# A change to a kernel

A Trainium2 kernel in raw Bass. Each change is traced through the code before it is run; then its result is given, and at the end why.

## The inputs

From the reference program:

~~~python
kernel_name = 'mk_gnn_preln_d4_gnn_r8_c46b52'
~~~

The reference program's inputs, by name, type and shape:

~~~text
x: float32 [12500, 64]
src: int32 [212500]
dst: int32 [212500]
edge_attr_16: float32 [212500, 16]
edge_attr_2: float32 [212500, 2]
edge_attr_32: float32 [212500, 32]
L0_gnn_weights: float32 [2, 25, 64, 64]
L0_gnn_roots: float32 [2, 64, 64]
L0_gnn_biases: float32 [2, 64]
L0_gnn_final_w: float32 [64, 192]
L0_gnn_final_b: float32 [64]
L2_gnn_mW1: float32 [160, 128]
L2_gnn_mb1: float32 [128]
L2_gnn_mW2: float32 [128, 64]
L2_gnn_mb2: float32 [64]
L2_gnn_uW1: float32 [128, 128]
L2_gnn_ub1: float32 [128]
L2_gnn_uW2: float32 [128, 64]
L2_gnn_ub2: float32 [64]
L3_gnn_W0: float32 [64, 144]
L3_gnn_b0: float32 [64]
L3_gnn_W1: float32 [64, 144]
L3_gnn_b1: float32 [64]
L3_gnn_W2: float32 [64, 144]
L3_gnn_b2: float32 [64]
L3_gnn_g0: float32 [64]
L3_gnn_be0: float32 [64]
L3_gnn_g1: float32 [64]
L3_gnn_be1: float32 [64]
~~~

## The kernel

This version passes the check below. Parts that the changes do not touch are left out, as marked.

~~~python
import concourse.bass as bass
from concourse import mybir
from contextlib import ExitStack
P = 128
F = 64
TILES = 15
CHUNKS = 3
NB_STEP = 9
CELLS = 16
CELL_W = 4 * F
CAT_E = 17
FEAT_E = 32
HID = 128
# ... lines 14 to 18 left out
AX = mybir.AxisListType
# ... lines 20 to 22 left out
        self.groups = -(-edges // (TILES * P))
        self.tiles = self.groups * TILES
        step = P * NB_STEP
        self.rows = -(-(nodes + 1 + P) // step) * step
        self.blocks = self.rows // P
        self.steps = self.blocks // NB_STEP
class Route:
    def __init__(self, name, groups, chunks, chunk_tiles, sem):
        self.name, self.fast = name, name == "fast"
        self.groups, self.chunks, self.chunk_tiles = groups, chunks, chunk_tiles
        self.oh_ready = sem("oh_ready")
        self.chunk_done = sem("chunk_done")
        self.win_staged = sem("win_staged")
        self.slots_staged = sem("slots_staged")
        self.scattered = sem("scattered")
        self.prod_ready = sem("prod_ready")
        self.ea_staged = sem("ea_staged")
        self.ea_scattered = sem("ea_scattered")
        self.oh_turned = sem("oh_turned")
        self.oht_ready = sem("oht_ready")
        self.hid_done = sem("hid_done")
        self.hid_added = sem("hid_added")
        self.hid_ready = sem("hid_ready")
        self.qidx_in = sem("qidx_in")
        self.q_in = sem("q_in")
        self.q_copied = sem("q_copied")
        self.row_staged = sem("row_staged")
        self.row_ready = sem("row_ready")
        self.idx_in = [sem(f"idx_in{c}") for c in range(chunks)]
        self.gathered = [sem(f"gathered{c}") for c in range(chunks)]
        self.ea_in = [sem(f"ea_in{c}") for c in range(chunks)]
        self.ef_in = [sem(f"ef_in{c}") for c in range(chunks)]
class Links:
    def __init__(self, dve, done, step, per_step):
        self.dve, self.done, self.base, self.per_step, self.n = dve, done, step * per_step, per_step, 0
    def __call__(self, instruction):
        self.n += 1
        instruction.then_inc(self.done, 1)
        self.dve.wait_ge(self.done, self.base + self.n)
    def end(self):
        assert self.n == self.per_step, (self.n, self.per_step)
def gnn_program(nc, z, t):
    with ExitStack() as ctx:
        def sb(name, shape, dt=F32):
            return ctx.enter_context(nc.sbuf_tensor(name, shape, dt))
        def dram(name, shape, dt=F32):
            return nc.dram_tensor(name, shape, dt).ap()
        ctx.enter_context(nc.allow_non_contiguous_dma(reason="columns of 128 indices"))
        named = {}
        def sem(name):
            if name not in named:
                named[name] = ctx.enter_context(nc.semaphore(name))
            return named[name]
        t_cell = dram("t_cell", (z.rows * CELLS, CELL_W))
        t_gcn = dram("t_gcn", (z.rows, F))
        t_p = dram("t_p", (z.rows, HID))
        t_q = dram("t_q", (z.rows, HID))
# ... lines 80 to 87 stand in the diff
                  ("sum", t_mp[1], F, dram("acc5", (z.rows, F))),
                  ("sum", t_mp[2], F, dram("acc6", (z.rows, F)))]
        X = sb("X", [P, z.blocks, F])
        H = sb("H", [P, z.blocks, F])
# ... lines 92 to 99 left out
        INVD = sb("INVD", [P, z.blocks])
        DINV = sb("DINV", [P, z.blocks])
# ... lines 102 to 106 left out
        IDENT = sb("IDENT", [P, P])
# ... lines 108 to 113 left out
        STAT = sb("STAT", [P, 4, F])
# ... lines 115 to 118 left out
        MWE = sb("MWE", [FEAT_E, HID])
# ... lines 120 to 122 left out
        UB1 = sb("UB1", [HID, 1])
        UW2 = sb("UW2", [HID, F])
        UB2 = sb("UB2", [P, F])
        WDS = sb("WDS", [2 * F, 3, F])
# ... lines 127 to 138 stand in the diff
        OHT = sb("OHT", [P, TILES // CHUNKS, P])
# ... lines 140 to 160 stand in the diff
        R0 = 3
        per_step = {"turned": (1, 2, 2, 1, 2, 2, 2, 2), "copied": (1, 2, 2, 1, 2, 2, 2, 2),
                    "stage0": (1, 1, 1, 1, 0, 1, 1, 1), "stage1": (0, 1, 1, 0, 1, 1, 1, 1),
# ... lines 164 to 167 left out
        fast = Route("fast", z.groups, CHUNKS, TILES // CHUNKS, sem)
# ... lines 169 to 174 left out
        def per_route(eng, flag, run):
            with eng.If(flag):
                run(fast)
            with eng.Else():
                run(slow)
        def over_groups(eng, route, body):
# ... lines 181 to 192 stand in the diff
            eng.wait_ge(flag_ready, 1)
            return eng.value_load(FLAG[0:1, 0:1], min_val=0, max_val=1)
        @block.sync
        def _(sp):
            loaded, zero_ready, zeroed = sem("loaded"), sem("zero_ready"), sem("zeroed")
# ... lines 198 to 216 left out
            for dst, src in todo:
                sp.dma_start(dst, src).then_inc(loaded, 16)
            sem_loaded_total[0] = 16 * len(todo)
            sp.wait_ge(zero_ready, 1)
            hold(sp)
            n = 0
            for acc, width in [(p[3], p[3].shape[1]) for p in passes] + [(acc_ea, CAT_E)]:
# ... lines 224 to 230 stand in the diff
            sp.dma_start(cell_idx, SLOTF[:, :].bitcast(I32)).then_inc(sem("cell_stored"), 16)
            sp.wait_ge(sem("edges_ready"), 1)
            hold(sp)
            sp.dma_start(X[:, :, :], t["x"].rearrange("(b p) f -> p b f", p=P)).then_inc(sem("x_in"), 16)
            sp.wait_ge(zeroed, 16 * n)
            hold(sp)
            sp.wait_ge(sem("cell_stored"), 16)
            hold(sp)
# ... lines 239 to 257 stand in the diff
                    hold(sp)
# ... lines 259 to 272 stand in the diff
                with sp.Fori(1, z.steps) as k:
                    body(k, False)
            def run_pass(n):
                kind, table, width, acc = passes[n]
                def run(r):
                    base = r.groups * n
                    def body(i, first):
                        for c in range(r.chunks):
                            at = i * (r.chunks * r.chunk_tiles) + c * r.chunk_tiles
                            if not first:
                                sp.wait_ge(r.gathered[c], 16 * r.chunk_tiles * (base + i))
                                hold(sp)
                            src = cell_idx if kind == "spline" else t["src"]
                            sp.dma_start(IDX[:, c, 0:r.chunk_tiles], src[:, bass.ds(at, r.chunk_tiles)]
                                         ).then_inc(r.idx_in[c], 16)
                            if n == 0 or kind == "mlp":
                                if not first:
                                    sp.wait_ge(r.chunk_done, r.chunks * (base + i - 1) + c + 1)
                                    hold(sp)
                            if n == 0:
                                sp.dma_start(EA[:, c, 0:r.chunk_tiles, :],
                                             t["ea17"][:, bass.ds(at, r.chunk_tiles), :]).then_inc(r.ea_in[c], 16)
                            if kind == "mlp":
                                sp.dma_start(EF[:, c, 0:r.chunk_tiles * P],
                                             t["ef"][:, bass.ds(at * P, r.chunk_tiles * P)]).then_inc(r.ef_in[c], 16)
                                if c == 0:
                                    if not first:
                                        sp.wait_ge(r.q_in, 16 * i)
                                        hold(sp)
                                    sp.dma_start(QIDX[:, :], SLOTI[:, bass.ds(i, 1)]).then_inc(r.qidx_in, 16)
# ... lines 303 to 305 left out
            end_phase("n0", [(sem("n0_cells_stored0"), z.steps * even), (sem("n0_cells_stored1"), z.steps * odd)],
# ... lines 307 to 318 left out
            end_phase("n1", [(sem("n1_cells_stored0"), z.steps * even), (sem("n1_cells_stored1"), z.steps * odd)],
# ... lines 320 to 328 left out
            def n2(k, first):
                load_sums("n2", passes[1][3], k, first)
                store_rows("n2", t_gcn, k, SQ[:, :, :], "rows")
            over_steps(n2)
            end_phase("n2", [(sem("n2_rows_stored"), 16 * z.steps)], z.steps)
            run_pass(2)
# ... lines 335 to 343 stand in the diff
            over_steps(n3)
            end_phase("n3", [(sem("n3_p_stored"), 16 * z.steps), (sem("n3_q_stored"), 16 * z.steps)], z.steps)
# ... lines 346 to 351 left out
            sp.dma_start(t_mp[0].rearrange("(b p) c -> p b c", p=P), H[:, :, :]).then_inc(sem("mp0_stored"), 16)
# ... lines 353 to 367 left out
            sp.dma_start(t["out"].rearrange("(b p) f -> p b f", p=P), X[:, :, :]).then_inc(sem("out_stored"), 16)
# ... lines 369 to 371 left out
        def _(pool):
            ints = sem("ints")
            nc.gpsimd.iota(INT[:, 0:P], pattern=[[1, P]], base=0, channel_multiplier=0).then_inc(ints, 1)
# ... lines 375 to 377 left out
            nc.gpsimd.iota(INT[:, 0:z.blocks], pattern=[[P, z.blocks]], base=0, channel_multiplier=1).then_inc(ints, 1)
# ... lines 379 to 381 left out
            def run_pass(n):
                kind, table, width, acc = passes[n]
                def run(r):
                    base = r.groups * n
                    ct = r.chunk_tiles
                    def scatter(j):
# ... lines 388 to 392 left out
                        to = bass.IndirectOffsetOnAxis(ap=SIDX[:, 0:1], axis=0)
# ... lines 394 to 398 left out
                    def body(i, first):
                        if kind == "mlp":
                            pool.wait_ge(r.qidx_in, 16 * (i + 1))
                            if not first:
                                pool.wait_ge(r.q_copied, i)
                            hold(pool)
                            nc.gpsimd.indirect_dma_start(QG[:, :], None, t_q, bass.IndirectOffsetOnAxis(
                                ap=QIDX[:, 0:1], axis=0)).then_inc(r.q_in, 16)
                        for c in range(r.chunks):
                            pool.wait_ge(r.idx_in[c], 16 * (base + i + 1))
                            if not first:
                                pool.wait_ge(r.chunk_done, r.chunks * (base + i - 1) + c + 1)
                            hold(pool)
                            for j in range(ct):
                                nc.gpsimd.indirect_dma_start(
                                    G[:, c, j * width:(j + 1) * width], None, table,
                                    bass.IndirectOffsetOnAxis(ap=IDX[:, c, j:j + 1], axis=0)
                                ).then_inc(r.gathered[c], 16)
                            if not first and c == min(1, r.chunks - 1):
                                scatter(i - 1)
                    over_groups(pool, r, body)
                    scatter(r.groups - 1)
                    pool.wait_ge(r.scattered, 16 * (base + r.groups))
                    if n == 0:
                        pool.wait_ge(r.ea_scattered, 16 * r.groups)
# ... lines 424 to 429 left out
        def _(pe):
# ... lines 431 to 438 left out
            def turn(ph, k, r, rounds, src, cols, rows=P):
                pe.wait_ge(sem(f"stage{r}"), since(ph, f"stage{r}") + k + 1)
                hold(pe)
                for b in range(NB_STEP):
                    last = nc.tensor.transpose(psT[0:cols, b * P:(b + 1) * P], src[:, b, 0:cols], IDENT[:, :])
                last.then_inc(sem("turned"), 1)
                pe.wait_ge(sem("copied"), since(ph, "copied") + rounds * k + r + 1)
            def cells(ph, k, first):
# ... lines 447 to 456 stand in the diff
            def products(ph, k, what, lhs, rhs, width, per_bank, at=R0):
                for b in range(NB_STEP):
                    col = (at + b // per_bank) * 512 + b % per_bank * width
                    for n, (lh, rh) in enumerate(zip(lhs, rhs)):
                        last = nc.tensor.matmul(PS[:, col:col + width], lh[:, b * P:(b + 1) * P], rh,
                                                start=(n == 0), stop=(n == len(lhs) - 1))
                last.then_inc(sem(f"{ph}_{what}"), 1)
            def over_steps(body):
                body(0, True)
                with pe.Fori(1, z.steps) as k:
                    body(k, False)
            def run_pass(n):
                kind, table, width, acc = passes[n]
                out_w = acc.shape[1]
# ... lines 471 to 500 stand in the diff
                                pe.wait_ge(r.ea_in[c], 16 * (i + 1))
                            if c == 0 and not first:
                                pe.wait_ge(r.win_staged, base + i)
                                if n == 0:
                                    pe.wait_ge(r.ea_staged, i)
                            if n == 0:
# ... lines 507 to 527 stand in the diff
                cells("n0", k, first)
            over_steps(n0)
            pe.wait_ge(phase_done, 1)
            run_pass(0)
            pe.wait_ge(pass_done, 1)
            pe.wait_ge(sem("wk1_in"), 16)
# ... lines 534 to 541 stand in the diff
            over_steps(n1)
            pe.wait_ge(phase_done, 2)
# ... lines 544 to 559 left out
            run_pass(3)
            pe.wait_ge(pass_done, 4)
# ... lines 562 to 568 stand in the diff
                turn("n4", k, 1, 2, ST, P)
                for j in range(NB_STEP // 3):
                    last = nc.tensor.matmul(bank(R0 + j, 3 * P), UW1[:, :], HT[:, j * 3 * P:(j + 1) * 3 * P],
                                            start=True, stop=True)
                last.then_inc(sem("n4_u_ps"), 1)
# ... lines 574 to 592 left out
        def _(act):
            copy = ACT.Copy
            def turned(ph, k, r, rounds, rows, to=HT):
                act.wait_ge(sem("turned"), since(ph, "turned") + rounds * k + r + 1)
                nc.scalar.activation(to[0:rows, :], psT[0:rows, :], copy).then_inc(sem("copied"), 1)
            def root(ph, k):
                act.wait_ge(sem("var"), since(ph, "var") + k + 1)
# ... lines 600 to 610 stand in the diff
                    body(k, False)
            def run_pass(n):
                kind, table, width, acc = passes[n]
# ... lines 614 to 633 stand in the diff
                            if n == 0:
                                act.wait_ge(r.ea_scattered, 16 * i)
                        if n == 0:
# ... lines 637 to 643 stand in the diff
                root("n0", k)
                turned("n0", k, 0, 1, F)
                cells("n0", k)
# ... lines 647 to 651 left out
            nc.scalar.activation(DINV[:, :], INVD[:, :], ACT.Sqrt).then_inc(sem("invroot_ready"), 1)
# ... lines 653 to 667 left out
            act.wait_ge(pass_done, 3)
            def n3(k, first):
# ... lines 670 to 675 stand in the diff
                    last = nc.scalar.activation(TP[:, 2 * j:2 * j + m, :], src[:, :, 0:HID], copy)
                last.then_inc(sem("n3_p_ready"), 1)
                for j in range(-(-NB_STEP // 2)):
                    m = min(2, NB_STEP - 2 * j)
                    src = bank(R0 + j, m * 2 * HID).rearrange("p (b w) -> p b w", w=2 * HID)
                    last = nc.scalar.activation(TQ[:, 2 * j:2 * j + m, :], src[:, :, HID:2 * HID], copy)
                last.then_inc(sem("n3_q_ready"), 1)
# ... lines 683 to 686 left out
            def n4(k, first):
# ... lines 688 to 690 left out
                for j in range(NB_STEP // 3):
                    last = nc.scalar.activation(UT[:, j * 3 * P:(j + 1) * 3 * P], bank(R0 + j, 3 * P), ACT.Relu,
                                                bias=UB1[:, 0:1])
                last.then_inc(sem("n4_u_ready"), 1)
# ... lines 695 to 709 left out
        def _(dve):
# ... lines 711 to 713 left out
            def link(instruction):
                count[0] += 1
                instruction.then_inc(setup, 1)
                dve.wait_ge(setup, count[0])
            def bc(ap, shape):
                return ap.unsqueeze(2).to_broadcast(shape)
            v.memset(MW1[F:F + 1, 0:HID], 0.0).then_inc(sem("weights_zeroed"), 1)
# ... lines 721 to 727 stand in the diff
            link(v.tensor_scalar(MASK[:, :], MASK[:, :], float(z.nodes), None, ALU.is_lt))
            link(v.tensor_scalar(IDENT[:, :], IOTA[:, :], PIDX[:, 0:1], None, ALU.is_equal))
# ... lines 730 to 735 left out
            base = STAT[:, 0:4, :].rearrange("p a f -> p (a f)")[:, 0:z.groups]
# ... lines 737 to 745 left out
            v.tensor_tensor(SMALL[:, 0:1], SMALL[:, 1:2], SMALL[:, 2:3], ALU.add).then_inc(sem("misfits_ready"), 1)
# ... lines 747 to 774 left out
            NF = [P, NB_STEP, F]
# ... lines 776 to 779 left out
            def part(a, k):
                return a[:, bass.ds(k * NB_STEP, NB_STEP)]
            def norm(ph, k, link):
# ... lines 783 to 791 left out
                dve.wait_ge(sem("rstd"), since(ph, "rstd") + k + 1)
                link(v.tensor_scalar(XC[:, :, :], XC[:, :, :], 0.0, None, ALU.max))
# ... lines 794 to 804 stand in the diff
            def finish(ph):
                v.tensor_copy(SMALL[:, 3:4], PIDX[:, :]).then_inc(sem("dve"), 1)
            def run_pass(n):
                kind, table, width, acc = passes[n]
# ... lines 809 to 814 stand in the diff
                            shape = [P, ct, P]
                            if not first:
                                dve.wait_ge(r.chunk_done, r.chunks * (base + i - 1) + c + 1)
                            if r.fast:
                                of, slots = REL, IOTA[:, :]
                            else:
                                hold(dve)
                                v.tensor_copy(ROWS[:, :], SLOTF[:, bass.ds(i, 1)].to_broadcast([P, P])
                                              ).then_inc(r.row_staged, 1)
                                dve.wait_ge(r.row_ready, base + i + 1)
                                of, slots = DSTF, ROW
                            v.tensor_tensor(OH[:, c, 0:ct, :], bc(of[:, bass.ds(at, ct)], shape),
                                            slots.unsqueeze(1).to_broadcast(shape), ALU.is_equal).then_inc(r.oh_ready, 1)
                            if kind == "spline":
                                dve.wait_ge(r.gathered[c], 16 * ct * (base + i + 1))
# ... lines 830 to 840 stand in the diff
                            col = DSTF[:, bass.ds(i, 1)]
                            hold(dve)
                            v.tensor_copy(ROWS[:, :], col.to_broadcast([P, P])).then_inc(sem("tile_staged"), 1)
# ... lines 844 to 849 left out
                            link(v.scalar_tensor_tensor(out=SLOTF[:, bass.ds(i, 1)], in0=SMALL[:, 1:2],
                                                        scalar=SMALL[:, 0:1], in1=col, op0=ALU.mult, op1=ALU.add))
                            hold(dve)
# ... lines 853 to 858 stand in the diff
                norm("n0", k, link)
                stage("n0", k, 0, part(H, k))
                cells("n0", k)
# ... lines 862 to 878 left out
            dlink(v.scalar_tensor_tensor(out=DINV[:, :], in0=S17[:, :, 16], scalar=0.0, in1=DINV[:, :],
                                         op0=ALU.is_gt, op1=ALU.mult))
# ... lines 881 to 894 stand in the diff
                cells("n1", k)
# ... lines 896 to 898 left out
            dve.wait_ge(phase_done, 2)
# ... lines 900 to 906 stand in the diff
                dve.wait_ge(sem("n2_f_ps"), k + 1)
                f = PS[:, 6 * 512:6 * 512 + NB_STEP * F].rearrange("p (b w) -> p b w", w=F)
                link(v.tensor_tensor(part(X, k), part(X, k), f, ALU.add))
# ... lines 910 to 912 left out
                v.tensor_tensor(SQ[:, :, :], part(H, k), bc(part(DINV, k), NF), ALU.mult).then_inc(sem("n2_rows_ready"), 1)
# ... lines 914 to 918 left out
            dve.wait_ge(pass_done, 3)
# ... lines 920 to 926 stand in the diff
                if not first:
                    dve.wait_ge(sem("n3_q_stored"), 16 * k)
                stage("n3", k, 0, part(H, k))
# ... lines 930 to 935 left out
            def n4(k, first):
                link = Links(dve, sem("n4_link"), k, 13)
# ... lines 938 to 945 left out
                v.tensor_tensor(ST[:, :, F:2 * F], agg, XC[:, :, :], ALU.add).then_inc(sem("stage1"), 1)
# ... lines 947 to 954 left out
            for l in range(3):
# ... lines 956 to 959 left out
                def n5(k, first):
                    link = Links(dve, sem(f"{ph}_link"), k, 3 if l < 2 else 4)
# ... lines 962 to 968 stand in the diff
                    m = PS[:, R0 * 512:R0 * 512 + NB_STEP * F].rearrange("p (b w) -> p b w", w=F)
# ... lines 970 to 981 left out
                blink = Links(dve, sem(f"{ph}_bn"), 0, 13)
# ... lines 983 to 992 left out
                v.tensor_reduce(STAT[:, 0, :], D.rearrange(by_f), AX.X, ALU.add).then_inc(sem(f"{ph}_colsum"), 1)
# ... lines 994 to 1002 left out
                v.tensor_scalar(H[:, :, :], H[:, :, :], 0.0, None, ALU.max).then_inc(sem(f"{ph}_normed"), 1)
                blink.n = 13
sem_loaded_total = [0]
def kernel(**inputs):
# ... lines 1007 to 1039 left out
    t = {n: nc.dram_tensor(f"in_{n}", arrays[f"in_{n}"].shape, mybir.dt.from_np(arrays[f"in_{n}"].dtype),
                           kind="ExternalInput").ap() for n in w}
# ... lines 1042 to 1045 left out
~~~

## The check

Each version is built for the chip and then run in the instruction-level simulator with its race detector on. The run must end, and the outputs must be finite and agree with the reference within bounds. A version can fail by a data race, a semaphore race, a deadlock, NaN or inf, wrong values, a read of memory that it has not written, or a refusal by the build. The simulator fills memory that was never written with NaN and refuses most reads of bytes that still belong to an earlier tile. The race detector takes semaphore waits and drains, with what follows from them, as order. Queue order serves between TensorE's matmuls and transposes, except in the row-tile case below; on another engine it does not order a compute instruction's write after an earlier compute instruction's read, whatever the distance. It also counts as data races, when nothing orders them, two engines on one PSUM bank and 32-partition quadrant, reads included; two matmuls from different row tiles of one tiling mode into one bank and quadrant; and two Pool instructions in which different Q7 cores both read or both write the same 16 partitions, the cores being counted from each operand's start partition. A wait on an engine's compute instruction covers its earlier compute instructions. Most reads of SBUF or PSUM bytes last written under another tensor's name are refused, padding included.

## Change 1, to the kernel above

~~~diff
--- before.py
+++ after.py
@@ -80,8 +80,8 @@
         t_mp = [dram(f"t_mp{l}", (z.rows, F)) for l in range(3)]
         cell_idx = dram("cell_idx", (P, z.tiles), I32)
         acc_ea = dram("acc_ea", (z.rows, CAT_E))
-        passes = [("spline", t_cell, CELL_W, dram("acc0", (z.rows, F))),
-                  ("spline", t_cell, CELL_W, dram("acc1", (z.rows, F))),
+        passes = [("spline", t_cell, CELL_W, dram("acc0", (z.rows, CELL_W))),
+                  ("spline", t_cell, CELL_W, dram("acc1", (z.rows, CELL_W))),
                   ("sum", t_gcn, F, dram("acc2", (z.rows, F))),
                   ("mlp", t_p, HID, dram("acc3", (z.rows, HID))),
                   ("sum", t_mp[0], F, dram("acc4", (z.rows, F))),
@@ -127,12 +127,19 @@
         WE = sb("WE", [CAT_E, 3, F])
         GAM = sb("GAM", [P, 2, F])
         BET = sb("BET", [P, 2, F])
-        G = sb("G", [P, CHUNKS, TILES // CHUNKS * CELL_W])
-        OH = sb("OH", [P, CHUNKS, TILES // CHUNKS, P])
+        RING = sb("RING", [P, 2 * CELLS * CELL_W])
+        g_end = TILES * CELL_W
+        oh_end = g_end + TILES * P
+        hs_end = oh_end + TILES * HID
+        G = RING[:, 0:g_end].rearrange("p (c w) -> p c w", c=CHUNKS)
+        OH = RING[:, g_end:oh_end].rearrange("p (c j e) -> p c j e", c=CHUNKS, e=P)
+        HS = RING[:, oh_end:hs_end].rearrange("p (c j e) -> p c j e", c=CHUNKS, e=HID)
+        HSC = RING[:, oh_end:hs_end].rearrange("p (c w) -> p c w", c=CHUNKS)
+        XW = RING[:, :].rearrange("p (n c) -> p n c", n=2)
         IDX = sb("IDX", [P, CHUNKS, TILES // CHUNKS], I32)
         SIDX = sb("SIDX", [P, 1], I32)
         QIDX = sb("QIDX", [P, 1], I32)
-        STG = sb("STG", [P, HID])
+        STG = sb("STG", [P, CELL_W])
         STE = sb("STE", [P, CAT_E])
         EA = sb("EA", [P, CHUNKS, TILES // CHUNKS, CAT_E])
         EF = sb("EF", [FEAT_E, CHUNKS, TILES // CHUNKS * P])
@@ -140,21 +147,21 @@
         QG = sb("QG", [P, HID])
         QW = sb("QW", [P, HID])
         ROWS = sb("ROWS", [P, P])
-        HS = sb("HS", [P, CHUNKS, TILES // CHUNKS, HID])
         ST = sb("ST", [P, NB_STEP, P])
         HT = sb("HT", [P, NB_STEP * P])
-        AG = sb("AG", [P, NB_STEP, HID])
+        AG = sb("AG", [P, NB_STEP * CELL_W])
         XC = sb("XC", [P, NB_STEP, F])
         SQ = sb("SQ", [P, NB_STEP, F])
-        XW = sb("XW", [P, 2, 25 * F])
-        TP = AG
         TQ = ST
+        def sums(width):
+            return AG[:, 0:NB_STEP * width].rearrange("p (b c) -> p b c", c=width)
+        TP = sb("TP", [P, NB_STEP, HID])
         UT = sb("UT", [HID, NB_STEP * P])
         T17 = UT
         PS = ctx.enter_context(nc.psum_tensor("PS", [P, 8 * 512], F32))
         def bank(b, cols, rows=P):
             return PS[0:rows, b * 512:b * 512 + cols]
-        WIN, WINE, ROW = bank(0, HID), bank(1, CAT_E), bank(6, P)
+        WIN, WINE, ROW = bank(0, CELL_W), bank(1, CAT_E), bank(6, P)
         OT = bank(2, TILES // CHUNKS * P)
         HIDP = bank(4, TILES // CHUNKS * P)
         psT = bank(0, NB_STEP * P)
@@ -181,12 +188,20 @@
             body(0, True)
             with eng.Fori(1, route.groups) as i:
                 body(i, False)
+        def corner_pairs(v):
+            row = bank(R0 + v, 5 * F)
+            return bass.AP(row.tensor, row.offset, [row.ap[0], [F, 4], [1, 2 * F]])
+        def halves(b, v):
+            cells = XW[:, b % 2, :].rearrange("p (v u c) -> p v u c", v=4, u=4)
+            upper = [cells[:, v - 1, :, 2 * F:4 * F]] if v > 0 else []
+            lower = [cells[:, v, :, 0:2 * F]] if v < 4 else []
+            return upper + lower
         def free_cells(eng, ph, k, b):
             mine = (NB_STEP + 1) // 2 if b % 2 == 0 else NB_STEP // 2
             before = k * mine + b // 2
             if isinstance(before, int) and before == 0:
                 return
-            eng.wait_ge(sem(f"{ph}_cells_stored{b % 2}"), before * 8 * 16)
+            eng.wait_ge(sem(f"{ph}_cells_stored{b % 2}"), before * 16)
         def hold(eng):
             eng.sem_inc(turn, 1)
         def load_flag(eng):
@@ -224,7 +239,7 @@
                 rows = acc.rearrange("(k p b) c -> p k (b c)", p=P, b=NB_STEP)
                 with sp.Fori(0, z.steps) as k:
                     sp.dma_start(rows[:, bass.ds(k, 1), :].rearrange("p k c -> p (k c)"),
-                                 AG[:, :, :].rearrange("p b c -> p (b c)")[:, 0:NB_STEP * width]).then_inc(zeroed, 16)
+                                 AG[:, 0:NB_STEP * width]).then_inc(zeroed, 16)
                 n += z.steps
             sp.wait_ge(sem("cell_ready"), 1)
             hold(sp)
@@ -239,19 +254,13 @@
             flag = load_flag(sp)
             def store_cells(ph, k, first):
                 for b in range(NB_STEP):
-                    sp.wait_ge(sem(f"{ph}_xw_act"), k * 3 * NB_STEP + 3 * (b + 1))
+                    sp.wait_ge(sem(f"{ph}_xw_act"), 4 * (k * NB_STEP + b + 1))
                     hold(sp)
-                    sp.wait_ge(sem(f"{ph}_xw_dve"), k * 2 * NB_STEP + 2 * (b + 1))
+                    sp.wait_ge(sem(f"{ph}_xw_dve"), 4 * (k * NB_STEP + b + 1))
                     hold(sp)
-                    rows = t_cell.rearrange("(n p v u) c -> n p v u c", p=P, v=4, u=4)
-                    to = rows[bass.ds(k * NB_STEP + b, 1)].rearrange("n p v u c -> (n p) v u c")
-                    w = XW[:, b % 2, :].rearrange("p (v u f) -> p v u f", v=5, u=5)
-                    for bit in range(2):
-                        for v in range(4):
-                            src = XW[:, b % 2, (v + bit) * 5 * F:(v + bit + 1) * 5 * F]
-                            pairs = bass.AP(src.tensor, src.offset, [src.ap[0], [F, 4], [1, 2 * F]])
-                            sp.dma_start(to[:, v, :, bit * 2 * F:(bit + 1) * 2 * F], pairs
-                                         ).then_inc(sem(f"{ph}_cells_stored{b % 2}"), 16)
+                    rows = t_cell.rearrange("(n p u) c -> n p (u c)", p=P, u=CELLS)
+                    sp.dma_start(rows[bass.ds(k * NB_STEP + b, 1)].rearrange("n p c -> (n p) c"), XW[:, b % 2, :]
+                                 ).then_inc(sem(f"{ph}_cells_stored{b % 2}"), 16)
             def end_phase(ph, stores, dve_steps):
                 for s, v in stores:
                     sp.wait_ge(s, v)
@@ -259,14 +268,14 @@
                 sp.wait_ge(sem("dve"), since(ph, "dve") + dve_steps)
                 hold(sp)
                 sp.sem_inc(phase_done, 1)
-            even, odd = (NB_STEP + 1) // 2 * 8 * 16, NB_STEP // 2 * 8 * 16
+            even, odd = (NB_STEP + 1) // 2 * 16, NB_STEP // 2 * 16
             def load_sums(ph, acc, k, first):
                 if not first:
                     sp.wait_ge(sem("sums_used"), since(ph, "sums_used") + k)
                     hold(sp)
                 width = acc.shape[1]
                 rows = acc.rearrange("(b p) c -> p b c", p=P)
-                sp.dma_start(AG[:, :, 0:width] if width < HID else AG[:, :, :],
+                sp.dma_start(sums(width),
                              rows[:, bass.ds(k * NB_STEP, NB_STEP), :]).then_inc(sem("sums_in"), 16)
             def over_steps(body):
                 body(0, True)
@@ -335,9 +344,6 @@
             sp.wait_ge(pass_done, 3)
             hold(sp)
             def n3(k, first):
-                if not first:
-                    sp.wait_ge(sem("n3_p_stored"), 16 * k)
-                    hold(sp)
                 load_sums("n3", passes[2][3], k, first)
                 store_rows("n3", t_p, k, TP[:, :, :], "p")
                 store_rows("n3", t_q, k, TQ[:, :, :], "q")
@@ -447,10 +453,8 @@
                 for b in range(NB_STEP):
                     for v in range(5):
                         if not (first and b == 0):
-                            if v % 2 == 0:
-                                pe.wait_ge(sem(f"{ph}_xw_act"), k * 3 * NB_STEP + 3 * (b - 1) + v // 2 + 1)
-                            else:
-                                pe.wait_ge(sem(f"{ph}_xw_dve"), k * 2 * NB_STEP + 2 * (b - 1) + v // 2 + 1)
+                            copied = sem(f"{ph}_xw_dve" if v % 2 else f"{ph}_xw_act")
+                            pe.wait_ge(copied, 4 * (k * NB_STEP + b - 1) + (1, 2, 3, 4, 4)[v])
                         nc.tensor.matmul(bank(R0 + v, 5 * F), HT[0:F, b * P:(b + 1) * P],
                                          WK[:, v * 5 * F:(v + 1) * 5 * F], start=True, stop=True
                                          ).then_inc(sem(f"{ph}_xw_ps"), 1)
@@ -471,30 +475,23 @@
                 def run(r):
                     base = r.groups * n
                     ct = r.chunk_tiles
+                    def row(i):
+                        if not r.fast:
+                            pe.wait_ge(r.row_staged, base + i + 1)
+                            nc.tensor.matmul(ROW, ROWS[:, :], IDENT[:, :], start=True, stop=True
+                                             ).then_inc(r.row_ready, 1)
+                    def sum_chunk(c, src, w):
+                        for j in range(ct):
+                            last = nc.tensor.matmul(WIN[:, 0:out_w], OH[:, c, j, :], src[:, c, j * w:(j + 1) * w],
+                                                    start=(c == 0 and j == 0),
+                                                    stop=(c == r.chunks - 1 and j == ct - 1))
+                        last.then_inc(r.chunk_done, 1)
                     def body(i, first):
                         for c in range(r.chunks):
-                            if not r.fast:
-                                pe.wait_ge(r.row_staged, base + i + 1)
-                                nc.tensor.matmul(ROW, ROWS[:, :], IDENT[:, :], start=True, stop=True
-                                                 ).then_inc(r.row_ready, 1)
+                            row(i)
                             pe.wait_ge(r.oh_ready, r.chunks * (base + i) + c + 1)
-                            if kind == "mlp":
-                                for j in range(ct):
-                                    last = nc.tensor.transpose(OT[:, j * P:(j + 1) * P], OH[:, c, j, :], IDENT[:, :])
-                                last.then_inc(r.oh_turned, 1)
-                                pe.wait_ge(r.ef_in[c], 16 * (i + 1))
-                                if c == 0:
-                                    pe.wait_ge(r.q_copied, i + 1)
-                                pe.wait_ge(r.oht_ready, r.chunks * i + c + 1)
-                                for j in range(ct):
-                                    nc.tensor.matmul(HIDP[:, j * HID:(j + 1) * HID], EF[:, c, j * P:(j + 1) * P],
-                                                     MWE[:, :], start=True, stop=False)
-                                    last = nc.tensor.matmul(HIDP[:, j * HID:(j + 1) * HID], OHT[:, j, :],
-                                                            QW[:, :], start=False, stop=True)
-                                last.then_inc(r.hid_done, 1)
-                                pe.wait_ge(r.hid_ready, r.chunks * i + c + 1)
-                            elif kind == "spline":
-                                pe.wait_ge(r.prod_ready, r.chunks * (r.groups * n + i) + c + 1)
+                            if kind == "spline":
+                                pe.wait_ge(r.prod_ready, r.chunks * (base + i) + c + 1)
                             else:
                                 pe.wait_ge(r.gathered[c], 16 * ct * (base + i + 1))
                             if n == 0:
@@ -507,21 +504,48 @@
                                 for j in range(ct):
                                     nc.tensor.matmul(WINE, OH[:, c, j, :], EA[:, c, j, :],
                                                      start=(c == 0 and j == 0), stop=(c == r.chunks - 1 and j == ct - 1))
-                            parts = 4 if kind == "spline" else 1
+                            sum_chunk(c, G, width)
+                    def sum_hidden(i, c):
+                        pe.wait_ge(r.hid_ready, r.chunks * i + c + 1)
+                        if c == 0:
+                            pe.wait_ge(r.win_staged, base + i)
+                        sum_chunk(c, HSC, HID)
+                    def mlp_body(i, first):
+                        for c in range(r.chunks):
+                            row(i)
+                            pe.wait_ge(r.oh_ready, r.chunks * (base + i) + c + 1)
                             for j in range(ct):
-                                for s in range(parts):
-                                    rhs = (HS[:, c, j, :] if kind == "mlp"
-                                           else G[:, c, j * width + s * F:j * width + (s + 1) * F])
-                                    last = nc.tensor.matmul(
-                                        WIN[:, 0:out_w], OH[:, c, j, :], rhs, start=(c == 0 and j == 0 and s == 0),
-                                        stop=(c == r.chunks - 1 and j == ct - 1 and s == parts - 1))
-                            last.then_inc(r.chunk_done, 1)
+                                last = nc.tensor.transpose(OT[:, j * P:(j + 1) * P], OH[:, c, j, :], IDENT[:, :])
+                            last.then_inc(r.oh_turned, 1)
+                            pe.wait_ge(r.ef_in[c], 16 * (i + 1))
+                            if c == 0:
+                                pe.wait_ge(r.q_copied, i + 1)
+                            if not (first and c == 0):
+                                pe.wait_ge(r.hid_added, r.chunks * i + c)
+                            pe.wait_ge(r.oht_ready, r.chunks * i + c + 1)
+                            for j in range(ct):
+                                nc.tensor.matmul(HIDP[:, j * HID:(j + 1) * HID], EF[:, c, j * P:(j + 1) * P],
+                                                 MWE[:, :], start=True, stop=False)
+                                last = nc.tensor.matmul(HIDP[:, j * HID:(j + 1) * HID], OHT[:, j, :],
+                                                        QW[:, :], start=False, stop=True)
+                            last.then_inc(r.hid_done, 1)
+                            if not r.fast:
+                                sum_hidden(i, c)
+                            elif c > 0:
+                                sum_hidden(i, c - 1)
+                            elif not first:
+                                sum_hidden(i - 1, r.chunks - 1)
                     if n == 0 and not r.fast:
                         with pe.Fori(0, z.tiles) as i:
                             pe.wait_ge(sem("tile_staged"), i + 1)
                             nc.tensor.matmul(ROW, ROWS[:, :], IDENT[:, :], start=True, stop=True
                                              ).then_inc(sem("tile_row"), 1)
-                    over_groups(pe, r, body)
+                    if kind == "mlp":
+                        over_groups(pe, r, mlp_body)
+                        if r.fast:
+                            sum_hidden(r.groups - 1, r.chunks - 1)
+                    else:
+                        over_groups(pe, r, body)
                 per_route(pe, flag, run)
             def n0(k, first):
                 turn("n0", k, 0, 1, ST, F)
@@ -534,8 +558,8 @@
             def n1(k, first):
                 turn("n1", k, 0, 2, ST, F)
                 if not first:
-                    pe.wait_ge(sem("n1_xw_act"), k * 3 * NB_STEP)
-                    pe.wait_ge(sem("n1_xw_dve"), k * 2 * NB_STEP)
+                    pe.wait_ge(sem("n1_xw_act"), k * 4 * NB_STEP)
+                    pe.wait_ge(sem("n1_xw_dve"), k * 4 * NB_STEP)
                 products("n1", k, "rf_ps", [HT[0:F + 1, :]], [RFW[0][:, :]], 2 * F, 4)
                 turn("n1", k, 1, 2, ST, F)
                 cells("n1", k, first)
@@ -562,7 +586,7 @@
             def n4(k, first):
                 pe.wait_ge(sem("sums_in"), since("n4", "sums_in") + 16 * (k + 1))
                 for b in range(NB_STEP):
-                    last = nc.tensor.transpose(psT[:, b * P:(b + 1) * P], AG[:, b, :], IDENT[:, :])
+                    last = nc.tensor.transpose(psT[:, b * P:(b + 1) * P], sums(HID)[:, b, :], IDENT[:, :])
                 last.then_inc(sem("turned"), 1)
                 pe.wait_ge(sem("copied"), since("n4", "copied") + 2 * k + 1)
                 products("n4", k, "agg_ps", [HT[:, :]], [MW2[:, :]], F, 8)
@@ -600,11 +624,11 @@
                 nc.scalar.activation(TINY[:, 3, :], TINY[:, 2, :], ACT.Sqrt).then_inc(sem("rstd"), 1)
             def cells(ph, k):
                 for b in range(NB_STEP):
+                    free_cells(act, ph, k, b)
                     for v in range(0, 5, 2):
                         act.wait_ge(sem(f"{ph}_xw_ps"), k * 5 * NB_STEP + 5 * b + v + 1)
-                        free_cells(act, ph, k, b)
-                        nc.scalar.activation(XW[:, b % 2, v * 5 * F:(v + 1) * 5 * F], bank(R0 + v, 5 * F), copy
-                                             ).then_inc(sem(f"{ph}_xw_act"), 1)
+                        for half in halves(b, v):
+                            nc.scalar.activation(half, corner_pairs(v), copy).then_inc(sem(f"{ph}_xw_act"), 1)
             def over_steps(body):
                 body(0, True)
                 with act.Fori(1, z.steps) as k:
@@ -614,20 +638,7 @@
                 out_w = acc.shape[1]
                 def run(r):
                     base = r.groups * n
-                    def body(i, first):
-                        if kind == "mlp":
-                            act.wait_ge(r.q_in, 16 * (i + 1))
-                            if not first:
-                                act.wait_ge(r.hid_done, r.chunks * i)
-                            nc.scalar.activation(QW[:, :], QG[:, :], copy).then_inc(r.q_copied, 1)
-                            for c in range(r.chunks):
-                                act.wait_ge(r.oh_turned, r.chunks * i + c + 1)
-                                nc.scalar.activation(OHT[:, 0:r.chunk_tiles, :],
-                                                     OT.rearrange("p (j e) -> p j e", e=P)[:, 0:r.chunk_tiles, :],
-                                                     copy).then_inc(r.oht_ready, 1)
-                                act.wait_ge(r.hid_added, r.chunks * i + c + 1)
-                                nc.scalar.activation(HS[:, c, 0:r.chunk_tiles, :], HS[:, c, 0:r.chunk_tiles, :],
-                                                     ACT.Relu).then_inc(r.hid_ready, 1)
+                    def stage_window(i, first):
                         act.wait_ge(r.chunk_done, r.chunks * (base + i + 1))
                         if not first:
                             act.wait_ge(r.scattered, 16 * (base + i))
@@ -637,7 +648,29 @@
                             nc.scalar.activation(STE[:, :], WINE, copy).then_inc(r.ea_staged, 1)
                         nc.scalar.activation(STG[:, 0:out_w], WIN[:, 0:out_w], copy).then_inc(r.win_staged, 1)
                         nc.scalar.activation(SIDX[:, :], SLOTI[:, bass.ds(i, 1)], copy).then_inc(r.slots_staged, 1)
-                    over_groups(act, r, body)
+                    def mlp_body(i, first):
+                        act.wait_ge(r.q_in, 16 * (i + 1))
+                        if not first:
+                            act.wait_ge(r.hid_done, r.chunks * i)
+                        nc.scalar.activation(QW[:, :], QG[:, :], copy).then_inc(r.q_copied, 1)
+                        for c in range(r.chunks):
+                            act.wait_ge(r.oh_turned, r.chunks * i + c + 1)
+                            nc.scalar.activation(OHT[:, 0:r.chunk_tiles, :],
+                                                 OT.rearrange("p (j e) -> p j e", e=P)[:, 0:r.chunk_tiles, :],
+                                                 copy).then_inc(r.oht_ready, 1)
+                            act.wait_ge(r.hid_added, r.chunks * i + c + 1)
+                            nc.scalar.activation(HS[:, c, 0:r.chunk_tiles, :], HS[:, c, 0:r.chunk_tiles, :],
+                                                 ACT.Relu).then_inc(r.hid_ready, 1)
+                            if c == 0 and r.fast and not first:
+                                stage_window(i - 1, False)
+                        if not r.fast:
+                            stage_window(i, first)
+                    if kind == "mlp":
+                        over_groups(act, r, mlp_body)
+                        if r.fast:
+                            stage_window(r.groups - 1, False)
+                    else:
+                        over_groups(act, r, stage_window)
                 per_route(act, flag, run)
             flag = load_flag(act)
             def n0(k, first):
@@ -670,6 +703,8 @@
                 root("n3", k)
                 turned("n3", k, 0, 1, F)
                 act.wait_ge(sem("n3_pq_ps"), k + 1)
+                if not first:
+                    act.wait_ge(sem("n3_p_stored"), 16 * k)
                 for j in range(-(-NB_STEP // 2)):
                     m = min(2, NB_STEP - 2 * j)
                     src = bank(R0 + j, m * 2 * HID).rearrange("p (b w) -> p b w", w=2 * HID)
@@ -721,7 +756,7 @@
             v.memset(RFW[1][F:F + 1, F:2 * F], 0.0).then_inc(sem("weights_zeroed"), 1)
             link(v.memset(ONES[:, :], 1.0))
             link(v.memset(HT[F:F + 1, :], 1.0))
-            v.memset(AG[:, :, :], 0.0).then_inc(sem("zero_ready"), 1)
+            v.memset(AG[:, :], 0.0).then_inc(sem("zero_ready"), 1)
             dve.wait_ge(sem("iota_ready"), 1)
             link(v.tensor_copy(PIDX[:, :], MASK[:, 0:1]))
             link(v.tensor_scalar(TRASH[:, :], PIDX[:, :], float(z.nodes + 1), None, ALU.add))
@@ -794,11 +829,11 @@
                 link(v.tensor_tensor(part(H, k), XC[:, :, :], bc(TINY[:, 3, :], NF), ALU.mult))
             def cells(ph, k):
                 for b in range(NB_STEP):
+                    free_cells(dve, ph, k, b)
                     for q in range(1, 5, 2):
                         dve.wait_ge(sem(f"{ph}_xw_ps"), k * 5 * NB_STEP + 5 * b + q + 1)
-                        free_cells(dve, ph, k, b)
-                        v.tensor_copy(XW[:, b % 2, q * 5 * F:(q + 1) * 5 * F], bank(R0 + q, 5 * F)
-                                      ).then_inc(sem(f"{ph}_xw_dve"), 1)
+                        for half in halves(b, q):
+                            v.tensor_copy(half, corner_pairs(q)).then_inc(sem(f"{ph}_xw_dve"), 1)
             def stage(ph, k, r, src, to=None):
                 hold(dve)
                 v.tensor_copy(ST[:, :, 0:F] if to is None else to, src).then_inc(sem(f"stage{r}"), 1)
@@ -809,6 +844,11 @@
                 def run(r):
                     base = r.groups * n
                     ct = r.chunk_tiles
+                    def add_rows(i, c):
+                        dve.wait_ge(r.gathered[c], 16 * ct * (base + i + 1))
+                        dve.wait_ge(r.hid_done, r.chunks * i + c + 1)
+                        v.tensor_tensor(HSC[:, c, 0:ct * HID], HIDP[:, 0:ct * HID],
+                                        G[:, c, 0:ct * HID], ALU.add).then_inc(r.hid_added, 1)
                     def body(i, first):
                         for c in range(r.chunks):
                             at = i * (r.chunks * ct) + c * ct
@@ -830,11 +870,12 @@
                                 g = G[:, c, 0:ct * CELL_W].rearrange("p (a f) -> p a f", f=F)
                                 w = COEF[:, bass.ds(at * 4, ct * 4)]
                                 v.tensor_tensor(g, g, bc(w, [P, ct * 4, F]), ALU.mult).then_inc(r.prod_ready, 1)
-                            if kind == "mlp":
-                                dve.wait_ge(r.gathered[c], 16 * ct * (base + i + 1))
-                                dve.wait_ge(r.hid_done, r.chunks * i + c + 1)
-                                v.tensor_tensor(HS[:, c, 0:ct, :].rearrange("p j h -> p (j h)"), HIDP[:, 0:ct * HID],
-                                                G[:, c, 0:ct * HID], ALU.add).then_inc(r.hid_added, 1)
+                            if kind == "mlp" and not r.fast:
+                                add_rows(i, c)
+                            elif kind == "mlp" and c > 0:
+                                add_rows(i, c - 1)
+                            elif kind == "mlp" and not first:
+                                add_rows(i - 1, r.chunks - 1)
                     if n == 0 and not r.fast:
                         with dve.Fori(0, z.tiles) as i:
                             link = Links(dve, sem("slots_dve"), i, 7)
@@ -853,6 +894,8 @@
                             link(v.tensor_copy(SLOTI[:, bass.ds(i, 1)], SLOTF[:, bass.ds(i, 1)]))
                             link.end()
                     over_groups(dve, r, body)
+                    if kind == "mlp" and r.fast:
+                        add_rows(r.groups - 1, r.chunks - 1)
                 per_route(dve, flag, run)
             def n0(k, first):
                 link = Links(dve, sem("n0_link"), k, 8)
@@ -881,14 +924,16 @@
             def spline_out(ph, k, link, h_stage):
                 stage(ph, k, 0, part(H, k))
                 dve.wait_ge(sem("sums_in"), since(ph, "sums_in") + 16 * (k + 1))
-                link(v.tensor_tensor(XC[:, :, :], AG[:, :, 0:F], bc(part(INVD, k), NF), ALU.mult))
+                parts = AG[:, :].rearrange("p (b s f) -> p b f s", s=4, f=F)
+                link(v.tensor_reduce(XC[:, :, :], parts, AX.X, ALU.add))
+                link(v.tensor_tensor(XC[:, :, :], XC[:, :, :], bc(part(INVD, k), NF), ALU.mult))
                 dve.wait_ge(sem(f"{ph}_rf_ps"), k + 1)
                 rf = PS[:, R0 * 512:R0 * 512 + NB_STEP * 2 * F].rearrange("p (b w) -> p b w", w=2 * F)
                 link(v.tensor_tensor(XC[:, :, :], XC[:, :, :], rf[:, :, 0:F], ALU.add))
                 link(v.tensor_scalar(part(H, k), XC[:, :, :], 0.0, None, ALU.max))
                 link(v.tensor_tensor(part(X, k), part(X, k), rf[:, :, F:2 * F], ALU.add))
             def n1(k, first):
-                link = Links(dve, sem("n1_link"), k, 4)
+                link = Links(dve, sem("n1_link"), k, 5)
                 spline_out("n1", k, link, True)
                 v.tensor_copy(SMALL[:, 3:4], PIDX[:, :]).then_inc(sem("sums_used"), 1)
                 stage("n1", k, 1, part(H, k))
@@ -900,7 +945,7 @@
             run_pass(1)
             dve.wait_ge(pass_done, 2)
             def n2(k, first):
-                link = Links(dve, sem("n2_link"), k, 13)
+                link = Links(dve, sem("n2_link"), k, 14)
                 spline_out("n2", k, link, False)
                 v.tensor_copy(SMALL[:, 3:4], PIDX[:, :]).then_inc(sem("sums_used"), 1)
                 stage("n2", k, 1, part(H, k))
@@ -920,7 +965,7 @@
             def n3(k, first):
                 link = Links(dve, sem("n3_link"), k, 10)
                 dve.wait_ge(sem("sums_in"), since("n3", "sums_in") + 16 * (k + 1))
-                link(v.tensor_tensor(XC[:, :, :], AG[:, :, 0:F], bc(part(DINV, k), NF), ALU.mult))
+                link(v.tensor_tensor(XC[:, :, :], sums(F), bc(part(DINV, k), NF), ALU.mult))
                 link(v.tensor_tensor(part(X, k), part(X, k), XC[:, :, :], ALU.add))
                 v.tensor_copy(SMALL[:, 3:4], PIDX[:, :]).then_inc(sem("sums_used"), 1)
                 norm("n3", k, link)
@@ -962,7 +1007,7 @@
                     link(v.tensor_scalar(TINY[:, 4, :], part(S17, k)[:, :, 16], 1.0, None, ALU.add))
                     link(v.tensor_tensor(ST[:, :, 0:F], part(H, k), bc(TINY[:, 4, :], NF), ALU.mult))
                     dve.wait_ge(sem("sums_in"), since(ph, "sums_in") + 16 * (k + 1))
-                    v.tensor_tensor(ST[:, :, F:2 * F], part(H, k), AG[:, :, 0:F], ALU.add).then_inc(sem("stage0"), 1)
+                    v.tensor_tensor(ST[:, :, F:2 * F], part(H, k), sums(F), ALU.add).then_inc(sem("stage0"), 1)
                     v.tensor_copy(SMALL[:, 3:4], PIDX[:, :]).then_inc(sem("sums_used"), 1)
                     v.tensor_scalar(XC[:, :, 0:CAT_E], part(S17, k), 1.0, None, ALU.add).then_inc(sem("stage1"), 1)
                     dve.wait_ge(sem(f"{ph}_m_ps"), k + 1)
~~~

### Trace

1. The hunks in order:
 - acc0 and acc1 widen from 64 to 256 columns.
 - `RING` (8192 fp32 per partition) holds views G, OH, HS/HSC and XW. STG is 256 wide, AG is flat with 2304 columns, and TP gets its own tensor. WIN is 256 columns of bank 0.
 - `corner_pairs` and `halves` are added. `free_cells` counts 16 per block.
 - Zeroing, `store_cells` (one DMA per block), `even`/`odd` and `load_sums` change. SP's n3_p_stored wait goes.
 - PE: the cell waits, `body`/`mlp_body`/`sum_hidden`, the n1 waits and n4's AG view change.
 - ACT: `cells`, `stage_window`, `mlp_body` and an n3 wait change.
 - DVE: `cells`, `add_rows`, a `tensor_reduce` in `spline_out`, link counts 5 and 14, and `sums(F)` change.

2. Space. G is [0,3840), OH [3840,5760), HS [5760,7680), and XW the whole 8192 as 2×4096. Old G+OH+HS+XW was 15360+7680+7680+12800 = 43520 B; RING is 32768 B. AG adds 4608, TP 4608 and STG 512. The net is −1024 B, so the allocation shrinks.

3. Cell layout. The old DMA put row v+bit, offset u·F, length 2F, into cell (v,u) at column bit·2F. Now row v goes to cell row v at 0:2F (v<4) and to cell row v−1 at 2F:4F (v>0). This is the same map. The source pattern [F,4],[1,2F] ends at 3F+2F = 320 = 5F, inside bank R0+v, with partitions in dim 0. Both sides are [P,4,128]. All eight half-rows per block are written, so the whole-block DMA reads no unwritten bytes of RING. Neither engine takes two PSUM inputs.

4. Cell counts. ACT: v=0 gives 1, v=2 gives 2, v=4 gives 1, so 4. DVE: v=1 and v=3 give 2 each, so 4. PE's `(1, 2, 3, 4, 4)[v]`: v=0 needs act 1, v=1 dve 2, v=2 act 3, v=3 dve 4, v=4 act 4. Each is the count after the last read of that bank in the previous block. At k=1, b=0, v=0 the wait is 4·8+1 = 33, the first ACT copy of block 8. The n1 waits of 36k before `products` match.

5. XW slot reuse. At b=2, k=0, `before` is 1 and the wait is 16, the store of block 0. At k=1, b=0 it is 5, so 80: blocks 0,2,4,6,8. At k=1, b=1 it is 4, so 64. The store waits for 4·(9k+b+1) on both engines. Can two stores share one semaphore in flight? The slot's next fill waits for its previous store, so no. `even` = 80 and `odd` = 64 per step match. The earlier position of `free_cells` makes no cycle, because the store it awaits depends only on block b−2.

6. Does XW overlay live pass data? After pass 0, n1's copies need n1_xw_ps, and PE issues that only after `pe.wait_ge(pass_done, 1)`. Pool ends a pass by waiting for `r.scattered`, which follows win_staged, chunk_done and prod_ready, so G and OH are finished with. In the other direction, `end_phase` waits for the stores before phase_done. `dve.wait_ge(phase_done, 2)` is printed before pass 1. DVE's wait before pass 0 and Pool's phase waits lie in parts left out.

7. Spline pass. `sum_chunk` multiplies by `G[:, c, j*256:(j+1)*256]`, N=256, into bank 0. `start` is set only on c=0, j=0. WINE is in bank 1, so its group's clear does not touch WIN. The Trainium skill's PSUM page gives the bank as the zero region. STG takes 256 columns. The scatter's slice of STG is left out.

8. Spline sums. Zeroing reads AG[:, 0:2304], all memset. `load_sums` fills [P,9,256]. The reduce view p b f s has three free dims and sums the four parts into [P,9,64], on the free axis, as VectorE requires. It and the following multiply are linked. spline_out has 5 links: n1 = 5, n2 = 13+1 = 14. sums_used follows the linked read.

9. TP. Without SP's wait, the load of k+1 writes AG only after sums_used, and AG no longer aliases TP. ACT waits for `n3_p_stored` ≥ 16k before rewriting TP. At k=1 that is step 0's store, which needs only ACT's own earlier n3_p_ready. TQ still aliases ST, and DVE's n3_q_stored wait stays.

10. Fast mlp, group 0. PE(0,0): transposes into banks 2–3, waits oht_ready 1, writes HIDP in banks 4–5, hid_done 1. DVE builds OH(0,1), then add(0,0), hid_added 1. PE(0,1) transposes, waits hid_added ≥ 1 and oht_ready 2. ACT reaches the second OHT copy after relu(0,0). PE then issues hid_done 2 and sum(0,0), with win_staged ≥ base already met by passes 0–2. PE(0,2) sums (0,1). Group 0's last add waits for DVE(1,0).

11. Group 1. OH(1,0) waits for chunk_done 3·base+1, given by sum(0,0). Then add(0,2), relu(0,2), and ACT enters body(1). Its q_in needs Pool's QG gather, which needs QIDX and q_copied ≥ 1. The QIDX load waits for q_in ≥ 16 and sum(0,0), both earlier. QW is rewritten after hid_done ≥ 3. PE(1,0) waits hid_added ≥ 3, writes HIDP and sums (0,2), giving chunk_done 3(base+1).

12. Is there a cycle with the window? ACT calls `stage_window(0)` after relu(1,0). That needs add(1,0), which needs OH(1,1) (chunk_done of (0,1), present), hid_done 4, and gathered[0]. Pool issues that gather before scatter(0), which comes after chunk 1's gathers. stage_window(0) needs sum(0,2), already issued in PE(1,0). Next comes the OHT copy (1,1), which PE(1,1) awaits before `sum_hidden(1,0)` and its win_staged ≥ base+1. Pool's chunk-2 gather waits for sum(0,2) and follows scatter(0). Everything advances. For middle i, stage_window(i−1) waits scattered ≥ 16(base+i−1), which is scatter(i−2), issued in Pool body(i−1).

13. Overwrites in the pipeline:
 - HS(i,c): DVE waited for chunk_done of (i−1,c) before OH(i,c), covering the sum and, through hid_ready, the relu.
 - G(i,c): Pool's chunk_done wait covers add(i−1,c) through the same chain.
 - OHT: oh_turned of the next chunk covers the matmuls before it in PE's order, which completes in program order.
 - HIDP: the hid_added wait. OT: oht_ready before the next transposes.
 - WIN: win_staged before c=0's sum.
 - EF: chunk_done follows the hidden matmuls.
 PE, ACT and DVE meet in one bank only across these waits.

14. Tail. DVE's `add_rows(r.groups - 1, r.chunks - 1)` gives hid_added 3·groups, releasing the last relu, PE's final `sum_hidden`, ACT's `stage_window(r.groups - 1, False)` and Pool's last scatter. The counts end where pass 4's base expects them. The slow route keeps add, sum and window inside each trip, and hid_added ≥ i at trip i is already met by the prior add.

15. Weighing. No printed line yields a fault. The riskiest accesses are the RING overlays at phase edges and the delayed window in fast mlp. The latter closes on `pe.wait_ge(r.win_staged, base + i)` with ACT's staging ahead of chunk 1's OHT copy. The former closes on `end_phase` and pass_done, with a residue in the unprinted phase waits before pass 0. The forecast is a pass.

Verdict before the run: it passes the check (chance of passing: 86 in 100).

### Result

The version passed the check.

## Why change 1 passed

A near version failed with a data race:

~~~text
PsumBankConflict: PSUM bank conflict (core 0): Activation READ(PS) and the earlier DVE READ(PS) both use PSUM bank 4, partitions 0-31, and nothing orders them: the earlier instruction is DVE instruction #52 and engine Activation is only synchronized with DVE instructions through #51.
Prior Instruction I-6183 : DVE TensorCopy wait:S[n0_xw_ps]>=2 out=[dt.float32@RING_set+128:[[8192, 128], [256, 4], [1, 128]]] in=[dt.float32@PS_set+2048:[[4096, 128], [64, 4], [1, 128]]]  update:S[n0_xw_dve]++1
[cut]
~~~

From that version to this one:

~~~diff
--- before.py
+++ after.py
@@ -192,7 +192,9 @@
             row = bank(R0 + v, 5 * F)
             return bass.AP(row.tensor, row.offset, [row.ap[0], [F, 4], [1, 2 * F]])
-        def cell_half(b, v, bit):
+        def halves(b, v):
             cells = XW[:, b % 2, :].rearrange("p (v u c) -> p v u c", v=4, u=4)
-            return cells[:, v, :, bit * 2 * F:(bit + 1) * 2 * F]
+            upper = [cells[:, v - 1, :, 2 * F:4 * F]] if v > 0 else []
+            lower = [cells[:, v, :, 0:2 * F]] if v < 4 else []
+            return upper + lower
         def free_cells(eng, ph, k, b):
             mine = (NB_STEP + 1) // 2 if b % 2 == 0 else NB_STEP // 2
@@ -452,8 +454,6 @@
                     for v in range(5):
                         if not (first and b == 0):
-                            if v < 4:
-                                pe.wait_ge(sem(f"{ph}_xw_act"), 4 * (k * NB_STEP + b - 1) + v + 1)
-                            if v > 0:
-                                pe.wait_ge(sem(f"{ph}_xw_dve"), 4 * (k * NB_STEP + b - 1) + v)
+                            copied = sem(f"{ph}_xw_dve" if v % 2 else f"{ph}_xw_act")
+                            pe.wait_ge(copied, 4 * (k * NB_STEP + b - 1) + (1, 2, 3, 4, 4)[v])
                         nc.tensor.matmul(bank(R0 + v, 5 * F), HT[0:F, b * P:(b + 1) * P],
                                          WK[:, v * 5 * F:(v + 1) * 5 * F], start=True, stop=True
@@ -626,8 +626,8 @@
                 for b in range(NB_STEP):
                     free_cells(act, ph, k, b)
-                    for v in range(4):
+                    for v in range(0, 5, 2):
                         act.wait_ge(sem(f"{ph}_xw_ps"), k * 5 * NB_STEP + 5 * b + v + 1)
-                        nc.scalar.activation(cell_half(b, v, 0), corner_pairs(v), copy
-                                             ).then_inc(sem(f"{ph}_xw_act"), 1)
+                        for half in halves(b, v):
+                            nc.scalar.activation(half, corner_pairs(v), copy).then_inc(sem(f"{ph}_xw_act"), 1)
             def over_steps(body):
                 body(0, True)
@@ -831,7 +831,8 @@
                 for b in range(NB_STEP):
                     free_cells(dve, ph, k, b)
-                    for q in range(1, 5):
+                    for q in range(1, 5, 2):
                         dve.wait_ge(sem(f"{ph}_xw_ps"), k * 5 * NB_STEP + 5 * b + q + 1)
-                        v.tensor_copy(cell_half(b, q - 1, 1), corner_pairs(q)).then_inc(sem(f"{ph}_xw_dve"), 1)
+                        for half in halves(b, q):
+                            v.tensor_copy(half, corner_pairs(q)).then_inc(sem(f"{ph}_xw_dve"), 1)
             def stage(ph, k, r, src, to=None):
                 hold(dve)
~~~

The rule is in the stated check and matches the skill's PSUM page: two engines on one bank and quadrant conflict, reads included. `corner_pairs(v)` reads bank `R0 + v`, and every interior row feeds two cell rows. The easy break is to split the work by destination half, so that both engines read the same row.

The near version did that. ACT ran `for v in range(4)` and DVE `for q in range(1, 5)`, so both read rows 1 to 3. The message names bank 4, which is `R0 + 1`. DVE's input offset of 2048 is 4·512, and its output `RING_set+128` is the upper half of a first-row cell. In this first block `free_cells` waits for nothing, so both engines' copies waited only on `n0_xw_ps`, and nothing ordered them against each other.

Here the split is by source bank. `for v in range(0, 5, 2)` gives ACT banks 3, 5 and 7, and `for q in range(1, 5, 2)` gives DVE banks 4 and 6. `halves` makes the bank's owner write both destinations: 1+2+1 copies on ACT, 2+2 on DVE. PE's single wait per bank, with `(1, 2, 3, 4, 4)[v]`, is then the count after the owner's last read. The two engines write disjoint slices of XW, and the store waits for four copies from each.

On a chip. No chip run of this version is shown, and a pass in the simulator leaves that open.

The trace in hindsight. The forecast was right. Step 4 came nearest to deciding it: its counts (ACT 1, 2, 1; DVE 2, 2) assign each bank to one engine, and they recount correctly. It tested them only for PE's reuse, however, and no step asked whether ACT and DVE could read one cells bank together. Step 15 ranked the RING overlays and the delayed window as riskiest, and passed over this.

One clause is false: step 5 says that the awaited store depends only on block b−2. At b=0 of a later step it is block 8 of the step before, and at b=1 block 7, as the step's own counts of 80 and 64 show. Those blocks still come earlier in each engine's order, so there is no cycle and the conclusion stands. Step 6 rests partly on left-out phase waits and the left-out scatter waits, step 7 on the left-out slice of STG, and step 14's slow route on the left-out chunk count. The pass settles the doubt about the waits before pass 0 for the simulator run; the route not taken there was not run.

To carry over. When PSUM evacuation that feeds two destinations per bank is shared between ScalarE and VectorE, list the source banks each engine reads, since read against read in one bank and quadrant also conflicts. Then recount the per-bank release waits.
